# A change to a kernel

A Trainium2 kernel in Tile for eight cores. Each change is traced through the code before it is run; then its result is given, and at the end why.

## The inputs

From the reference program:

~~~python
kernel_name = 'mk_adj_resnorm_d4_adj_128_351ec7'
~~~

The reference program's inputs, by name, type and shape, before any split over the cores:

~~~text
x: bfloat16 [4096, 128]
adj: bfloat16 [4096, 4096]
L0_gnn_W: bfloat16 [128, 128]
L0_gnn_a: bfloat16 [256, 1]
L1_gnn_W0: bfloat16 [3, 128, 256]
L1_gnn_b0: bfloat16 [256]
L1_gnn_W1: bfloat16 [3, 256, 128]
L1_gnn_b1: bfloat16 [128]
L2_gnn_weight: bfloat16 [128, 128]
L2_gnn_att_src: bfloat16 [1, 4, 32]
L2_gnn_att_dst: bfloat16 [1, 4, 32]
L2_gnn_bias: bfloat16 [128]
L3_gnn_W_self: bfloat16 [128, 128]
L3_gnn_W_neigh: bfloat16 [128, 128]
~~~

## The kernel

This version passes the check below. Parts that the changes do not touch are left out, as marked.

~~~python
import concourse.bass as bass
import concourse.tile as tile
from concourse import mybir
from concourse.masks import make_identity
from contextlib import ExitStack
A = mybir.AluOpType
AF = mybir.ActivationFunctionType
AX = mybir.AxisListType
BF = mybir.dt.bfloat16
F32 = mybir.dt.float32
I32 = mybir.dt.int32
RG = [list(range(8))]
EPS = 1e-5
SAFE = 60.0
# ... lines 15 to 68 stand in the diff
    out = outs[0]
    def sync_dep(later, earlier):
        tc.add_manual_dep(later.ins if hasattr(later, "ins") else later, (earlier.ins if hasattr(earlier, "ins") else earlier).name,
                          mybir.DependencyInfo(mybir.DependencyClass.Sync, mybir.DependencyReason.DATA), reason="order")
    es = ExitStack()
    with es:
        man = es.enter_context(ExitStack())
        man.enter_context(tc.manual_schedule())
# ... lines 77 to 91 stand in the diff
        nc.scalar.dma_start(out=a2[:], in_=ins["L0_gnn_a"][:, :].rearrange("(k p) o -> p (k o)", p=128))
        pid = nc.sync.partition_id()
        base = pid * 512
        xo = eP.tile([128, 4, 128], BF, name="xo")
        nc.sync.dma_start(out=xo[:], in_=x[bass.ds(base, 512), :].rearrange("(p b) f -> p b f", b=4))
        adjT = big.tile([128, 32, 512], BF, name="adjT")
        posT = big.tile([128, 32, 512], BF, name="posT")
        adjC = big.tile([128, 32, 512], BF, name="adjC")
        A2 = posT
        adjrow_v = adj[bass.ds(base, 512), :].rearrange("(p b) j -> p b j", b=4)
        rows = [adjC[:, 4 * i:4 * i + 4, :].rearrange("p c f -> p (c f)") for i in range(8)]
        def load_row(i):
            return nc.sync.dma_start(out=rows[i], in_=adjrow_v[:, i // 2, (i % 2) * 2048:(i % 2 + 1) * 2048])
        ident = const.tile([128, 128], BF, name="ident")
        make_identity(nc, ident[:])
        nc.scalar.preload_act_table_set("natural_log_exp_and_others")
        ones_row = const.tile([1, 512], BF, name="ones_row")
        nc.vector.memset(ones_row[:], 1.0)
        zrow = const.tile([1, 128], BF, name="zrow")
        nc.vector.memset(zrow[:], 0.0)
        m32 = const.tile([128, 32], BF, name="m32")
        sel = const.tile([128, 5], F32, name="sel")
        def zero_bank(bank, n):
            nc.tensor.matmul(bank[:, 0:n], zrow[:], ones_row[:, 0:n], start=True, stop=False)
# ... lines 116 to 122 stand in the diff
        exB = const.tile([128, NE], BF, name="exB")
        ex = [t.rearrange("p (r b f) -> p r b f", r=8, b=4) for t in (exA[:, 0:NE], exB[:], exA[:, NE:2 * NE])]
        ev2 = exA.rearrange("p (r b f) -> p r b f", r=8, b=4)
        ev2f = exA32[:].rearrange("p (r b f) -> p r b f", r=8, b=4)
# ... lines 127 to 133 stand in the diff
        for i in range(3):
            load_row(i)
        sem_i = [0]
        def send(dst, src, acq, pat="R p f -> S p R f"):
            s = cc.sems[sem_i[0]]
            sem_i[0] += 1
            inc = cc.remote_dma_broadcast_einops(dst, src, remote_sem=s, repeat=pat)
            cc.wait_inc(s, inc, acquire=[acq])
        tW = tp("tW")
        nc.tensor.transpose(tW[:, 0:128], W[:], ident[:])
        WT = eP.tile([128, 128], BF, name="WT")
        nc.vector.tensor_copy(WT[:], tW[:, 0:128])
        pWa = mm("pWa")
        nc.tensor.matmul(pWa[:, 0:2], WT[:], a2[:], start=True, stop=True)
        wahl = const.tile([128, 4], BF, name="wahl")
        nc.vector.tensor_copy(wahl[:, 0:2], pWa[:, 0:2])
        nc.vector.tensor_tensor(wahl[:, 2:4], pWa[:, 0:2], wahl[:, 0:2], A.subtract)
        tX = tp("tX")
        for b in range(4):
            nc.tensor.transpose(tX[:, b * 128:(b + 1) * 128], xo[:, b, :], ident[:])
        xT = eP.tile([128, 4, 128], BF, name="xT")
        nc.vector.tensor_copy(xT[:].rearrange("p b f -> p (b f)"), tX[:, 0:512])
        pU = mm("pU")
        for b in range(4):
            nc.tensor.matmul(pU[:, b * 4:b * 4 + 4], xT[:, b, :], wahl[:], start=True, stop=True)
        u32 = const.tile([128, 4, 2], F32, name="u32")
        nc.vector.tensor_reduce(u32[:], pU[:, 0:16].rearrange("p (b k t) -> p b t k", b=4, k=2), AX.X, A.add)
# ... lines 161 to 166 left out
        lastU = nc.vector.tensor_tensor(miUv[:, :, :, 1], u32[:], miUv[:, :, :, 0], A.subtract)
        send(evU[:], miU[:], evU[:], "R p b f -> S p R b f")
        nc.vector.tensor_tensor(m32[:], ident[:, 0:32], ident[:, 32:64], A.add)
        nc.vector.tensor_tensor(m32[:], m32[:], ident[:, 64:96], A.add)
        nc.vector.tensor_tensor(m32[:], m32[:], ident[:, 96:128], A.add)
        m4 = m32[:, 0:4].rearrange("p (t k) -> p t k", k=2)
        nc.vector.tensor_tensor(sel[:, 0:2], m4[:, :, 0], m4[:, :, 1], A.add)
        nc.vector.tensor_copy(sel[:, 2:3], m32[:, 4:5])
        nc.vector.tensor_copy(sel[:, 3:5], m32[:, 0:2])
        sync_dep(load_row(3), lastU)
        for i in range(4, 8):
            load_row(i)
        ones_col = const.tile([128, 1], BF, name="ones_col")
        nc.vector.memset(ones_col[:], 1.0)
        epst = const.tile([128, 1], F32, name="epst")
        nc.vector.memset(epst[:], EPS)
        def cload(name, shape, ap, eng=nc.sync):
            t = (wL if name in ("W0", "b0r", "b1r") else const).tile(shape, BF, name=name)
# ... lines 185 to 196 left out
        Ws = cload("Ws", [128, 128], ins["L3_gnn_W_self"][:, :])
        Wn = cload("Wn", [128, 128], ins["L3_gnn_W_neigh"][:, :])
        negc = const.tile([128, 4], F32, name="negc")
        hw = eP.tile([128, 4, 128], F32, name="hw")
        ngs = {}
        def tr_half(i):
            b, hf = i // 2, i % 2
            bs = slice(b * 128, (b + 1) * 128)
            rv = rows[i].rearrange("p (r q k) -> p r k q", r=4, k=4)
            for q in range(2):
                t = tp("tA")
                c0 = hf * 16 + q * 8
                for k in range(8):
                    c = c0 + k
                    nc.tensor.transpose(t[:, k * 128:(k + 1) * 128], rv[:, c // 4 - 4 * hf, c % 4, :], ident[:])
# ... lines 212 to 215 left out
                else:
                    nc.scalar.copy(dst, src)
        def mk(i):
            b, hf = i // 2, i % 2
            bs = slice(b * 128, (b + 1) * 128)
            ng = ngp.tile([128, 16, 128], BF, name="ng", bufs=3)
            ngs[i] = ng
            cs = slice(hf * 16, hf * 16 + 16)
# ... lines 224 to 226 left out
        ngx = tc.sbuf_pool(name="ngp", bufs=1, reuse_waits="tile")
        ngp = ngx.__enter__()
        def l0a_half(i):
            b, hf = i // 2, i % 2
            bs = slice(b * 128, (b + 1) * 128)
            if hf == 0:
                accL[b] = mm(f"acc{b}")
                zero_bank(accL[b], 128)
            acc = accL[b]
            for k in range(16):
# ... lines 237 to 239 left out
                nc.tensor.matmul(o, posU[:, c, :], posT[:, c, bs], start=False, stop=False, tile_position=(0, 32 * t))
            for k in range(16):
# ... lines 242 to 244 left out
                nc.tensor.matmul(o, negU[:, c, :], ngs[i][:, k, :], start=False, stop=(c >= 28), tile_position=(0, 32 * t))
        asbs, pe3s = {}, {}
        def asb_(b):
            asbs[b] = wk.tile([128, 128], F32, name="asb", bufs=2)
            nc.vector.tensor_copy(asbs[b][:], accL[b][:, 0:128])
        def pe3_(b):
            pe3s[b] = mm(f"pe3_{b}")
            nc.tensor.matmul(pe3s[b][:, 0:3], asbs[b][:], sel[:, 0:3], start=True, stop=True)
        def ech(b):
            e3 = wk.tile([128, 3], F32, name="e3")
            nc.scalar.activation(e3[:], pe3s[b][:, 0:3], AF.Copy, scale=0.2)
            e8 = wk.tile([128, 2], F32, name="e8")
            nc.scalar.activation(e8[:], pe3s[b][:, 0:2], AF.Relu, scale=0.8)
            e2t = wk.tile([128, 2], F32, name="e2t")
            nc.gpsimd.tensor_tensor(e2t[:], e3[:, 0:2], e8[:], A.add)
            e2l = e2t[:]
            ec = wk.tile([128, 1], F32, name="ec")
            nc.gpsimd.tensor_scalar(ec[:], e2l[:, 0:1], SAFE, -SAFE, A.min, A.max)
            w1 = wk.tile([128, 1], F32, name="w1")
            nc.scalar.activation(w1[:], ec[:], AF.Exp)
            nc.scalar.activation(mi[0][:, b, 0:128], hw[:, b, :], AF.Copy, scale=w1[:, 0:1])
            nc.scalar.copy(mi[0][:, b, 128:129], w1[:])
            ehl = mi[0][:, b, 130:134].rearrange("p (t k) -> p t k", k=2)
            nc.gpsimd.tensor_copy(ehl[:, :, 0], e2l)
            nc.gpsimd.tensor_tensor(ehl[:, :, 1], e2l, ehl[:, :, 0], A.subtract)
            f2 = wk.tile([128, 2], F32, name="f2")
            nc.gpsimd.tensor_scalar(f2[:, 0:1], e2l[:, 0:1], SAFE, None, A.is_gt)
            nc.gpsimd.tensor_scalar(f2[:, 1:2], e2l[:, 0:1], -SAFE, None, A.is_lt)
            nc.gpsimd.tensor_tensor(mi[0][:, b, 129:130], f2[:, 0:1], f2[:, 1:2], A.add)
            nc.gpsimd.tensor_copy(negc[:, b:b + 1], e3[:, 2:3])
            send(ex[0][:, :, b, :], mi[0][:, b, :], ex[0][:, :, b, :])
# ... lines 276 to 284 left out
        pH = mm("pH")
        for b in range(4):
            nc.tensor.matmul(pH[:, b * 128:(b + 1) * 128], xT[:, b, :], W[:], start=True, stop=True)
        nc.scalar.copy(hw[:].rearrange("p b f -> p (b f)"), pH[:])
# ... lines 289 to 319 left out
        ngx.__exit__(None, None, None)
        def prod(acc, src, width=128, pre=False, after=None, lhs=None, tail=2, flip=True):
            after = after or {}
            def one(b, r, q, st, sp):
                c = 4 * r + q
                a_ = adjT[:, c, b * 128:(b + 1) * 128]
                if flip:
                    return nc.tensor.matmul(acc[b][:, 0:width], a_, src(r, q), start=st, stop=sp)
                return nc.tensor.matmul(acc[b][:, 0:width], src(r, q), a_, start=st, stop=sp)
            first = {}
            for q in range(4 - tail):
                for r in range(8):
                    for b in range(4):
                        m = one(b, r, q, (not pre) and q == 0 and r == 0, False)
                        if r == 0 and b == 0:
                            first[q] = m
                if ("q", q) in after:
                    after["q", q](first[q])
            for b in range(4):
                for q in range(4 - tail, 4):
                    for r in range(8):
                        one(b, r, q, False, q == 3 and r == 7)
                    if (b, q) in after:
                        after[b, q]()
        adjC_v = adj[:, bass.ds(base, 512)].rearrange("(r p b) m -> p r b m", r=8, b=4)
        def load_C(rs_, gate):
            for r in rs_:
                d = nc.sync.dma_start(out=adjC[:, r * 4:(r + 1) * 4, :], in_=adjC_v[:, r, :, :])
                sync_dep(d, gate)
        def square(rs_):
            for r in rs_:
                nc.vector.tensor_tensor(A2[:, r * 4:(r + 1) * 4, :], adjC[:, r * 4:(r + 1) * 4, :], adjC[:, r * 4:(r + 1) * 4, :], A.mult)
        def ln_block(y, dst, mv, rs, b):
            ln_stats(y, mv, b)
            return ln_norm(y, dst, mv, rs, b)
        def ln_stats(y, mv, b):
            st = wk.tile([128, 6], F32, name="st")
            nc.vector.bn_stats(st[:], y)
            nc.vector.bn_aggr(mv[:, b, :], st[:])
        def ln_norm(y, dst, mv, rs, b, eng=None):
            lnv = wk.tile([128, 1], F32, name="lnv")
            nc.scalar.activation(lnv[:], mv[:, b, 1:2], AF.Ln, bias=epst[:, 0:1])
            nc.scalar.activation(rs[:, b:b + 1], lnv[:], AF.Exp, scale=-0.5)
            return (eng or nc.vector).tensor_scalar(dst, y, mv[:, b, 0:1], rs[:, b:b + 1], A.subtract, A.mult)
        def ln_tiles(nm):
            return (const.tile([128, 4, 2], F32, name="mv" + nm), const.tile([128, 4], F32, name="rs" + nm))
        def own_T(src, d, name):
            t = tp("t" + name)
            for b in range(4):
                nc.tensor.transpose(t[:, b * 128:(b + 1) * 128], src(b), ident[:])
            nc.vector.tensor_copy(d[:], t[:, 0:512])
        accs = [mm(f"n0_{b}") for b in range(4)]
        pden = mm("pden")
        rd = const.tile([128, 4], F32, name="rd")
        flg = const.tile([1, 1], I32, name="flg")
        badb = const.tile([128, 1], BF, name="badb")
        y0 = eP.tile([128, 4, 128], F32, name="y0")
        pden2 = mm("pden2")
        pdv = pden2[:, 0:8].rearrange("p (b k) -> p b k", k=2)
        dsb = eP.tile([128, 512], F32, name="dsb")
        def den_mm(q):
            if q == 0:
                zero_bank(pden, 512)
            for r in range(8):
                t = r % 4
                nc.tensor.matmul(pden[32 * t:32 * t + 2, :], ex[0][:, r, q, 128:130], posT[:, 4 * r + q, :],
                                 start=False, stop=(q == 3 and r >= 4), tile_position=(0, 32 * t))
# ... lines 387 to 391 left out
        def derived():
            global_["Wd0"] = Wd0 = wL.tile([128, 256], BF, name="Wd0")
            nc.vector.tensor_tensor(Wd0[:], W0[:, 0, :], W0[:, 2, :], A.subtract)
            global_["W02"] = W02 = wL.tile([128, 256], BF, name="W02")
            nc.vector.tensor_scalar(W02[:], W0[:, 2, :], 2.0, None, A.mult)
            global_["V"] = V = wL.tile([128, 2, 3, 128], BF, name="V")
            nc.vector.tensor_scalar(V[:, :, 0, :], W1[:, :, 2, :], 2.0, None, A.mult)
            nc.vector.tensor_copy(V[:, :, 1, :], W1[:, :, 1, :])
            nc.vector.tensor_tensor(V[:, :, 2, :], W1[:, :, 0, :], W1[:, :, 2, :], A.subtract)
            hm = const.tile([128, 4], BF, name="hm")
            nc.vector.tensor_reduce(hm[:], ident[:].rearrange("p (h k) -> p h k", h=4), AX.X, A.max)
            asd = const.tile([128, 8], BF, name="asd")
            af = const.tile([128, 2], F32, name="af")
            nc.vector.tensor_copy(af[:, 0:1], ats[:])
            nc.vector.tensor_copy(af[:, 1:2], atd[:])
            nc.vector.tensor_scalar(asd[:, 0:4], hm[:], af[:, 0:1], None, A.mult)
            nc.vector.tensor_scalar(asd[:, 4:8], hm[:], af[:, 1:2], None, A.mult)
            pv = mm("pv")
            nc.tensor.matmul(pv[:, 0:8], L2w[:], asd[:], start=True, stop=True)
            tw = tp("tw")
            nc.tensor.transpose(tw[:, 0:128], L2w[:], ident[:])
            global_["HW2"] = HW2 = const.tile([128, 140], BF, name="HW2")
            nc.vector.tensor_copy(HW2[:, 0:128], tw[:, 0:128])
            for k, m_ in enumerate((-0.8, 1.0, 0.2)):
# ... lines 416 to 421 stand in the diff
            nc.scalar.copy(bib[:], pb[:, 0:128])
        global_ = {}
        def exact_attention():
            with tc.sbuf_pool(name="fb", bufs=1) as fb:
                scr = posT[:].rearrange("p c f -> p (c f)").bitcast(F32).rearrange("p (t c m) -> p t c m", t=2, c=8)
                S, T1 = scr[:, 0], scr[:, 1]
                P = fb.tile([128, 8, 512], BF, name="P")
                xf = fb.tile([128, 8, 4, 128], BF, name="xf")
                nc.sync.dma_start(out=xf[:], in_=x[:, :].rearrange("(r p b) f -> p r b f", r=8, b=4))
                ee = fb.tile([128, 2, 32], F32, name="ee")
                exv = exA[:, 0:NE].rearrange("p (c f) -> p c f", f=PW0)
                for t in range(2):
                    nc.vector.tensor_tensor(ee[:, t, :], exv[:, :, 130 + 2 * t], exv[:, :, 131 + 2 * t], A.add)
                i32 = fb.tile([128, 128], F32, name="i32")
                nc.vector.tensor_copy(i32[:], ident[:])
# ... lines 437 to 444 left out
                pA, pB, pC = mm("fpA"), mm("fpB"), mm("fpC")
                def scores(k):
                    At = adjT[:, 8 * k:8 * k + 8, :]
                    eb = [ee[:, t, 8 * k:8 * k + 8].unsqueeze(2).to_broadcast([128, 8, 512]) for t in range(2)]
                    nc.vector.scalar_tensor_tensor(S, At, 0.0, eb[0], A.is_gt, A.mult)
                    nc.vector.scalar_tensor_tensor(T1, At, 0.0, eb[1], A.is_lt, A.mult)
                    nc.vector.tensor_tensor(S, S, T1, A.add)
                    nc.vector.tensor_scalar(T1, At, 0.0, -9e15, A.is_equal, A.mult)
                    nc.vector.tensor_tensor(S, S, T1, A.add)
                for k in range(4):
                    scores(k)
                    dst = mx if k == 0 else dg
                    nc.vector.tensor_reduce(dst[:], S.rearrange("p c m -> p m c"), AX.X, A.max)
# ... lines 458 to 461 left out
                nc.vector.tensor_reduce(m4[:], pA[:].rearrange("p (b j) -> p b j", b=4), AX.X, A.max)
                for b in range(4):
                    nc.vector.tensor_scalar(dg[:, b * 128:(b + 1) * 128], i32[:], m4[:, b:b + 1], None, A.mult)
                nc.tensor.matmul(pA[:], o32[:], dg[:], start=True, stop=True)
                nc.vector.tensor_copy(mx[:], pA[:])
                for k in range(4):
                    scores(k)
                    nc.vector.tensor_tensor(S, S, mx[:].unsqueeze(1).to_broadcast([128, 8, 512]), A.subtract)
                    nc.scalar.activation(P[:], S, AF.Exp)
                    for c in range(8):
                        nc.tensor.matmul(pB[:], obf[:], P[:, c, :], start=(k == 0 and c == 0), stop=(k == 3 and c == 7))
                    nc.vector.tensor_tensor(P[:], P[:], adjT[:, 8 * k:8 * k + 8, :], A.mult)
                    for c in range(8):
                        nc.tensor.matmul(pC[:], xf[:, 2 * k + c // 4, c % 4, :], P[:, c, :], start=(k == 0 and c == 0), stop=(k == 3 and c == 7))
                nc.vector.reciprocal(mx[:], pB[:])
                nc.vector.tensor_tensor(zT[:], pC[:], mx[:], A.mult)
                for b in range(4):
                    nc.tensor.matmul(pA[:, b * 128:(b + 1) * 128], zT[:, b * 128:(b + 1) * 128], W[:], start=True, stop=True)
                nc.vector.tensor_tensor(yx[:].rearrange("p b f -> p (b f)"), yx[:].rearrange("p b f -> p (b f)"), pA[:], A.add)
                nc.vector.memset(rd[:], 0.0)
        def guard():
            bad = wk.tile([128, 4], F32, name="bad")
            nc.vector.tensor_tensor(bad[:], pdv[:, :, 1], negc[:], A.add)
            bad1 = wk.tile([128, 1], F32, name="bad1")
            nc.vector.tensor_reduce(bad1[:], bad[:], AX.X, A.add)
            nc.vector.tensor_copy(badb[:], bad1[:])
            nc.vector.tensor_scalar(rd[:], pdv[:, :, 0], 1e-37, None, A.max)
            nc.vector.reciprocal(rd[:], rd[:])
        def guard2():
            pf = pden2[:, 8:9]
            nc.tensor.matmul(pf[0:1, 0:1], ones_col[:], badb[:], start=True, stop=True)
            nc.vector.tensor_scalar(flg[:], pf[0:1, 0:1], 0.0, None, A.is_gt)
        def take_guard():
            rv = nc.values_load(flg[0:1, 0:1], min_val=0, max_val=1)
            with tc.If(rv > 0):
                exact_attention()
        def dens(first):
            load_C((0, 1, 2, 3), first)
            derived()
            for q in range(4):
# ... lines 502 to 517 stand in the diff
        l1x = tc.sbuf_pool(name="l1", bufs=1, reuse_waits="tile")
        l1 = l1x.__enter__()
        x1T = l1.tile([128, 512], BF, name="x1T")
        Y1T = l1.tile([128, 512], BF, name="Y1T")
        Y2T = l1.tile([128, 512], BF, name="Y2T")
        hT = l1.tile([128, 2, 512], BF, name="hT")
        accs = [mm(f"n1_{b}") for b in range(4)]
# ... lines 525 to 537 stand in the diff
        def q1_2(first):
            load_C((6, 7), first)
            own_T(lambda b: Y1[:, b, 0:128], Y1T, "Y1T")
            for b in range(4):
                phb[b] = mm(f"ph{b}")
                bs = slice(b * 128, (b + 1) * 128)
                for h in range(2):
                    hs = slice(h * 128, (h + 1) * 128)
                    o = phb[b][:, hs]
                    nc.tensor.matmul(o, b0r[:, hs], ones_row[:, 0:128], start=(h == 0), stop=False)
                    nc.tensor.matmul(o, Wd0[:, hs], x1T[:, bs], start=False, stop=False)
                    nc.tensor.matmul(o, W0[:, 1, hs], Y1T[:, bs], start=False, stop=False)
        def fin2a(b):
            bs = slice(b * 128, (b + 1) * 128)
            nc.vector.tensor_copy(Y2T[:, bs], accs2[b][:, 0:128])
        Es = {}
        def fin2b(b):
            bs = slice(b * 128, (b + 1) * 128)
            pv_ = phb[b][:, 0:256].rearrange("p (h m) -> p h m", h=2)
            for h in range(2):
                nc.tensor.matmul(pv_[:, h, :], W02[:, h * 128:(h + 1) * 128], Y2T[:, bs], start=False, stop=(h == 1))
            E = wk.tile([128, 2, 128], F32, name="E")
            nc.scalar.activation(E[:], pv_, AF.Relu, scale=-1.0)
            nc.scalar.activation(E[:], E[:], AF.Exp, scale=-1.0)
            Es[b] = (E, pv_)
        def fin2h(b):
            E, pv_ = Es[b]
            nc.vector.scalar_tensor_tensor(hT[:, :, b * 128:(b + 1) * 128], E[:], -1.0, pv_, A.add, A.max)
        accs3 = [None] * 4
        def fin2c(b):
            bs = slice(b * 128, (b + 1) * 128)
            pt = mm(f"pt{b}")
            for h in range(2):
                nc.tensor.matmul(pt[:, 0:128], hT[:, h, bs], V[:, h, 0, :], start=(h == 0), stop=(h == 1))
            mark[b] = nc.vector.tensor_copy(T2[:, b, 0:128], pt[:, 0:128])
            send(ex[0][:, :, b, 0:128], T2[:, b, 0:128], ex[0][:, :, b, 0:128])
        def pre(k):
            def f(b):
                accs3[b] = mm(f"n{k}_{b}")
                if k == 4:
                    nc.tensor.matmul(accs3[b][:, 0:128], ones_row[:, 0:128], b1r[:], start=True, stop=False)
                for h in range(2):
                    nc.tensor.matmul(accs3[b][:, 0:128], hT[:, h, b * 128:(b + 1) * 128], V[:, h, k - 2, :], start=(h == 0 and k == 3), stop=False)
            return f
        square((3, 4, 5))
        prod(accs2, lambda r, q: ex[2][:, r, q, 0:128], flip=False, after={("q", 1): q1_2,
# ... lines 584 to 595 left out
        square((6, 7))
        accs = list(accs3)
        Q = mi[1]
        def fin3(b, accs=accs):
            mark[b] = nc.vector.tensor_copy(Q[:, b, 0:128], accs[b][:, 0:128])
            send(ex[1][:, :, b, 0:128], Q[:, b, 0:128], ex[1][:, :, b, 0:128])
        prod(accs, lambda r, q: ex[0][:, r, q, 0:128], pre=True, after={
             (0, 3): lambda: fin3(0), (1, 3): lambda: fin3(1), (2, 3): lambda: fin3(2), (3, 3): lambda: fin3(3)})
        pre4 = pre(4)
        for b in range(4):
            pre4(b)
        accs = list(accs3)
        mv1, rs1 = ln_tiles("1")
# ... lines 609 to 614 stand in the diff
            E4 = wk.tile([128, 128], F32, name="E4")
            nc.scalar.activation(E4[:], accs[b][:, 0:128], AF.Relu, scale=-1.0)
            nc.scalar.activation(E4[:], E4[:], AF.Exp, scale=-1.0)
            y = wk.tile([128, 128], F32, name="y")
            nc.vector.scalar_tensor_tensor(y[:], E4[:], -1.0, accs[b][:, 0:128], A.add, A.max)
            y2 = wk.tile([128, 128], F32, name="y2", bufs=4)
            nc.vector.tensor_tensor(y2[:], y[:], x1k[:, b, :], A.add)
            ln_stats(y2[:], mv1, b)
            ys[b] = y2
        def fin4n(b):
            ln_norm(ys[b][:], x2[:, b, :], mv1, rs1, b)
        def fin4b(b):
            t = tp("tx2")
            nc.tensor.transpose(t[:, 0:128], x2[:, b, :], ident[:])
            nc.scalar.copy(x2T[:, b, :], t[:, 0:128])
        def fin4c(b):
            ph = mm("phs")
            nc.tensor.matmul(ph[:, 0:140], x2T[:, b, :], HW2[:], start=True, stop=True)
            pd = mm("pd")
            for h in range(4):
                nc.tensor.matmul(pd[:, h * 128:(h + 1) * 128], vdb[:, h, :], x2T[:, b, :], start=True, stop=True)
# ... lines 636 to 648 stand in the diff
        pds = {}
        def fin4d(b):
            nc.scalar.activation(Dv[:, b], pds[b][:].rearrange("p (h m) -> p h m", h=4), AF.Exp, scale=0.8)
        prod(accs, lambda r, q: ex[1][:, r, q, 0:128], pre=True, after={
             (0, 3): lambda: fin4a(0), (1, 3): lambda: (fin4a(1), fin4n(0)), (2, 3): lambda: (fin4a(2), fin4n(1)),
             (3, 3): lambda: (fin4a(3), fin4b(0), fin4n(2))})
        fin4c(0)
        fin4b(1)
        fin4n(3)
        fin4c(1)
        fin4d(0)
        fin4b(2)
        fin4c(2)
        fin4d(1)
# ... lines 663 to 804 stand in the diff
~~~

## The check

Each version is built for the chip and then run in the instruction-level simulator with its race detector on. The run must end, and the outputs must be finite and agree with the reference within bounds. A version can fail by a data race, a semaphore race, a deadlock, NaN or inf, wrong values, a read of memory that it has not written, or a refusal by the build. The simulator fills memory that was never written with NaN and refuses most reads of bytes that still belong to an earlier tile. Tile gives a tile its slot at its first write; tiles of one tag take their slots in the order in which the code first writes them, while other ready work may be reordered; a deadlock over slots is found when the kernel is built.

## Change 1, to the kernel above

~~~diff
--- before.py
+++ after.py
@@ -15,54 +15,56 @@
 ET = mybir.EngineType
 def input_shard_spec():
     return {}
+NA = 20
 def l2_plan():
-    order = []
-    for k in range(16):
-        order += [(k // 8 * 2, k % 8), (k // 8 * 2 + 1, k % 8)]
-    TG, TA, TT, TP = 1.3, 2.83, 1.135, 4.0
-    dve = act = pool = 0.0
-    act_q = [c for c in order if c[0] % 2 == 1]
-    dve_q = [c for c in order if c[0] % 2 == 0]
-    act_q, extra = act_q[:-1], act_q[-1:]
-    dve_q += extra
+    act_q = [(q, r) for q in (1, 2, 3) for r in range(8)][:NA]
+    dve_q = [(0, r) for r in range(8)] + [(q, r) for q in (1, 2, 3) for r in range(8)][NA:]
+    TG, TA, TT, TP = 1.3, 0.92, 1.14, 4.05
+    end = 41.0
     ev = []
     ready = []
-    act_t = 0.0
-    for c in act_q:
-        act_t += TA
-        ready.append((act_t, c))
-        ev.append((act_t - TA, "GA", c))
-        ev.append((act_t, "den", c, "a"))
+    t = 1.5
+    free = [0.0, 0.0]
+    for i, c in enumerate(act_q):
+        if i % 4 == 0:
+            ev.append((max(0.0, t - 2.5 * (i > 0)), "st", c, i // 4))
+            t += 0.5
+        for k in range(2):
+            ev.append((max(free[k], 1.55) + 0.001 * k, "arg", c, k, i))
+            ev.append((t, "GA", c, k))
+            t += TA
+            free[k] = t
+        ready.append((t, c))
+        ev.append((t + 0.3, "den", c, "a"))
+    dve = pool = 0.0
     left = 32
     pend = []
     while left:
         due = [r for r in ready if r[0] <= dve]
         if pend:
             c, g = pend.pop(0)
-            if pool <= dve and left > 3:
+            if pool <= dve + 1.0 and max(pool, dve) + TP < end:
                 st = max(pool, dve)
                 pool = st + TP
                 ev.append((st, "TP", c))
-                ev.append((pool, "num", c, g))
+                ev.append((pool + 0.3, "num", c, g))
             else:
                 ev.append((dve, "TD", c))
                 dve += TT
-                ev.append((dve, "num", c, g))
+                ev.append((dve + 0.3, "num", c, g))
             left -= 1
         elif due:
-            t, c = due[0]
+            pend.append((due[0][1], "a"))
             ready.remove(due[0])
-            pend.append((c, "a"))
         elif dve_q:
             c = dve_q.pop(0)
             ev.append((dve, "GD", c))
             dve += TG
-            ev.append((dve, "den", c, "d"))
+            ev.append((dve + 0.3, "den", c, "d"))
             pend.append((c, "d"))
         else:
             dve = min(r[0] for r in ready)
-    ev = sorted(ev, key=lambda e: e[0])
-    return ev
+    return sorted(ev, key=lambda e: e[0])
 def kernel(tc, ins, outs):
     nc = tc.nc
     x, adj = ins["x"], ins["adj"]
@@ -77,15 +79,16 @@
         const = es.enter_context(tc.sbuf_pool(name="const", bufs=1))
         big = es.enter_context(tc.sbuf_pool(name="big", bufs=1))
         wk = es.enter_context(tc.sbuf_pool(name="wk", bufs=3))
-        ps = es.enter_context(tc.psum_pool(name="ps", bufs=1))
+        psx = tc.psum_pool(name="ps", bufs=1)
+        PS = [psx.__enter__()]
         wLx = tc.sbuf_pool(name="wl1", bufs=1, reuse_waits="tile")
         wL = wLx.__enter__()
         ePx = tc.sbuf_pool(name="early", bufs=1, reuse_waits="tile")
         eP = ePx.__enter__()
         def mm(name):
-            return ps.tile([128, 512], F32, name=name, tag="mm", bufs=8)
+            return PS[0].tile([128, 512], F32, name=name, tag="mm", bufs=8)
         def tp(name):
-            return ps.tile([128, 1024], BF, name=name, tag="mm", bufs=8)
+            return PS[0].tile([128, 1024], BF, name=name, tag="mm", bufs=8)
         W = const.tile([128, 128], BF, name="W")
         a2 = const.tile([128, 2], BF, name="a2")
         nc.scalar.dma_start(out=W[:], in_=ins["L0_gnn_W"][:, :])
@@ -116,7 +119,7 @@
         evU = const.tile([128, 8, 4, 4], BF, name="evU")
         miU = const.tile([128, 4, 4], BF, name="miU")
         PW0 = 134
-        PW2 = 284
+        PW2 = 292
         NE = 32 * PW0
         exA32 = const.tile([128, 16 * PW2], F32, name="exA")
         exA = exA32[:].bitcast(BF)
@@ -127,7 +130,8 @@
         mi = [const.tile([128, 4, PW0], BF, name=f"mi{i}") for i in range(3)]
         miPf = const.tile([128, 4, PW2 // 2], F32, name="miP")
         mi2 = miPf[:].bitcast(BF)
-        W2N = [144, 284, 144, 284]
+        W2N = [144, 292, 292, 292]
+        nc.vector.memset(mi2[:, :, 144:160], 0.0)
         NS = 1 + 4 * 8
         cctx = tc.collective(replica_groups=RG, shared_outs=[evU[:], exA32[:], exB[:], adjC[:, 0:8, :]], sems=NS)
         cc = cctx.__enter__()
@@ -416,6 +420,9 @@
                 nc.vector.tensor_scalar(HW2[:, 128 + 4 * k:132 + 4 * k], pv[:, 0:4], m_, None, A.mult)
             global_["vdb"] = vdb = const.tile([128, 4, 128], BF, name="vdb")
             nc.vector.tensor_copy(vdb[:], pv[:, 4:8].unsqueeze(2).to_broadcast([128, 4, 128]))
+            global_["vdx"] = vdx = const.tile([128, 4, 32], BF, name="vdx")
+            nc.vector.memset(vdx[:], 0.0)
+            nc.vector.tensor_copy(vdx[:, :, 0:2], pv[:, 4:8].unsqueeze(2).to_broadcast([128, 4, 2]))
             pb = mm("pb")
             nc.tensor.matmul(pb[:, 0:128], ones_row[:, 0:128], bir[:], start=True, stop=True)
             global_["bib"] = bib = const.tile([128, 128], F32, name="bib")
@@ -502,16 +509,18 @@
                 den_mm(q)
         mv0, rs0 = ln_tiles("0")
         x1 = mi[1]
+        nc.gpsimd.memset(x1[:, :, 128:129], 1.0)
+        rgd = const.tile([128, 4], F32, name="rgd")
         mark = {}
         def fin0(b):
             nc.vector.scalar_tensor_tensor(y0[:, b, :], accs[b][:, 0:128], rd[:, b:b + 1], yx[:, b, :], A.mult, A.add)
             ln_stats(y0[:, b, :], mv0, b)
         def fin0n(b):
             ln_norm(y0[:, b, :], x1[:, b, 0:128], mv0, rs0, b)
-            send(ex[1][:, :, b, 0:128], x1[:, b, 0:128], ex[1][:, :, b, 0:128])
+            send(ex[1][:, :, b, 0:129], x1[:, b, 0:129], ex[1][:, :, b, 0:129])
         prod(accs, lambda r, q: ex[0][:, r, q, 0:128], after={("q", 1): dens, (0, 3): lambda: (den_sum(), guard()),
              (1, 2): guard2, (1, 3): lambda: (take_guard(), fin0(0), fin0(1), fin0n(0)), (2, 3): lambda: (fin0(2), fin0n(1)), (3, 3): lambda: (fin0(3), fin0n(2), fin0n(3))})
-        Wd0, W02, V, HW2, vdb, bib = (global_[k] for k in ("Wd0", "W02", "V", "HW2", "vdb", "bib"))
+        Wd0, W02, V, HW2, vdb, vdx, bib = (global_[k] for k in ("Wd0", "W02", "V", "HW2", "vdb", "vdx", "bib"))
         x1k = const.tile([128, 4, 128], BF, name="x1k")
         nc.gpsimd.tensor_copy(x1k[:], x1[:, :, 0:128])
         ePx.__exit__(None, None, None)
@@ -525,13 +534,15 @@
         Y1 = mi[2]
         def fin1(b):
             mark[b] = nc.vector.tensor_copy(Y1[:, b, 0:128], accs[b][:, 0:128])
+            nc.vector.tensor_scalar(rgd[:, b:b + 1], accs[b][:, 128:129], 1.0, None, A.max)
             send(ex[2][:, :, b, 0:128], Y1[:, b, 0:128], ex[2][:, :, b, 0:128])
         def q1_1(first):
             load_C((4, 5), first)
             own_T(lambda b: x1[:, b, 0:128], x1T, "x1T")
         square((0, 1, 2))
-        prod(accs, lambda r, q: ex[1][:, r, q, 0:128], after={("q", 1): q1_1,
+        prod(accs, lambda r, q: ex[1][:, r, q, 0:129], width=129, after={("q", 1): q1_1,
              (0, 3): lambda: fin1(0), (1, 3): lambda: fin1(1), (2, 3): lambda: fin1(2), (3, 3): lambda: fin1(3)})
+        nc.vector.reciprocal(rgd[:], rgd[:])
         accs2 = [mm(f"n2_{b}") for b in range(4)]
         phb = [None] * 4
         T2 = mi[0]
@@ -609,6 +620,7 @@
         x2 = const.tile([128, 4, 128], BF, name="x2")
         x2T = const.tile([128, 4, 128], BF, name="x2T")
         D = const.tile([128, 4, 512], BF, name="D")
+        Mv = const.tile([128, 512], BF, name="Mv")
         Dv = D[:].rearrange("p h (m g) -> p g h m", g=4)
         ys = {}
         def fin4a(b):
@@ -636,13 +648,16 @@
             sc = miPf[:, b, 64:76]
             e12 = wk.tile([128, 12], F32, name="e12")
             nc.scalar.activation(e12[:], ph[:, 128:140], AF.Exp)
-            nc.gpsimd.tensor_copy(sc[:, 0:8], e12[:, 0:8])
             nc.vector.tensor_copy(mi2[:, b, 0:128], ph[:, 0:128])
             if W2N[b] > 144:
-                nc.gpsimd.tensor_scalar(sc[:, 8:12], e12[:, 8:12], -1.0, None, A.mult)
-                nc.gpsimd.tensor_copy(mi2[:, b, 152:156], e12[:, 8:12])
-                nc.vector.tensor_tensor(mi2[:, b, 156:284].rearrange("p (h f) -> p h f", h=4), ph[:, 0:128].rearrange("p (h f) -> p h f", h=4),
+                p16 = mi2[:, b, 144:160].rearrange("p (h k) -> p h k", k=4)
+                nc.gpsimd.tensor_copy(mi2[:, b, 160:164], e12[:, 8:12])
+                nc.gpsimd.tensor_copy(p16[:, :, 0], e12[:, 4:8])
+                nc.gpsimd.tensor_scalar(p16[:, :, 2], mi2[:, b, 160:164], -1.0, None, A.mult)
+                nc.gpsimd.tensor_tensor(p16[:, :, 1], e12[:, 4:8], p16[:, :, 0], A.subtract)
+                nc.vector.tensor_tensor(mi2[:, b, 164:292].rearrange("p (h f) -> p h f", h=4), ph[:, 0:128].rearrange("p (h f) -> p h f", h=4),
                                         e12[:, 8:12].unsqueeze(2).to_broadcast([128, 4, 32]), A.mult)
+            nc.gpsimd.tensor_copy(sc[:, 0:8], e12[:, 0:8])
             w_ = W2N[b]
             send(ev2f[:, :, b, 0:w_ // 2], miPf[:, b, 0:w_ // 2], ev2f[:, :, b, 0:w_ // 2])
             pds[b] = pd
@@ -663,142 +678,185 @@
         fin4b(3)
         fin4c(3)
         fin4d(2)
+        pdx = mm("pdx")
+        nc.tensor.matmul(pdx[:], vdx[:].rearrange("p h k -> p (h k)"), x2T[:].rearrange("p b f -> p (b f)"), start=True, stop=True)
         fin4d(3)
+        nc.scalar.activation(Mv[:].rearrange("p (m g) -> p g m", g=4), pdx[:].rearrange("p (g m) -> p g m", g=4), AF.Exp, scale=0.8)
         x2b = const.tile([128, 4, 128], F32, name="x2b")
         l1x.__exit__(None, None, None)
         wLx.__exit__(None, None, None)
         l2 = es.enter_context(tc.sbuf_pool(name="l2", bufs=1, reuse_waits="tile"))
-        pdn = mm("pdn")
-        pnm = mm("pnm")
-        pfx = mm("pfx")
+        psx.__exit__(None, None, None)
+        ps2x = tc.psum_pool(name="ps2", bufs=1, reuse_waits="tile")
+        ps2 = ps2x.__enter__()
+        pdn, pnm, pfx, pst = (ps2.tile([128, 512], F32, name=n) for n in ("pdn", "pnm", "pfx", "pst"))
+        pair = [ps2.tile([128, 1024], F32, name=f"pair{k}") for k in range(2)]
         ev = l2_plan()
-        pe_ev = [e for e in ev if e[1] in ("den", "num")]
-        dens_ = [e for e in pe_ev if e[1] == "den"]
-        nums = [e for e in pe_ev if e[1] == "num"]
+        dens_ = [e for e in ev if e[1] == "den"]
+        nums = [e for e in ev if e[1] == "num"]
         fixes = [e for e in dens_ if e[3] == "a"]
+        stc = [e[2] for e in ev if e[1] == "arg" and e[3] == 0]
         pn_first = [True]
         Gs, Ts = {}, {}
-        Gb = [l2.tile([128, 4, 512], BF, name=f"G{i}") for i in range(6)]
+        Gb = [l2.tile([128, 4, 512], BF, name=f"G{i}") for i in range(5)]
         Tb = [l2.tile([128, 4, 512], BF, name=f"T{i}") for i in range(5)]
+        St = l2.tile([128, NA, 128], BF, name="St")
         nc.gpsimd.tensor_tensor(x2b[:], x2[:], bib[:].unsqueeze(1).to_broadcast([128, 4, 128]), A.add)
-        if True:
-            for e in ev:
-                q, r = e[2]
-                c = 4 * r + q
-                sc = ev2f[:, r, q, 64:76]
-                if e[1] in ("GA", "GD"):
-                    G = Gb[len(Gs) % len(Gb)]
-                    Gs[c] = G[:]
+        def newG(c):
+            if c not in Gs:
+                Gs[c] = Gb[len(Gs) % len(Gb)][:]
+            return Gs[c]
+        for e in ev:
+            q, r = e[2]
+            c = 4 * r + q
+            sc = ev2f[:, r, q, 64:76]
+            if e[1] == "st":
+                i0 = 4 * e[3]
+                grp = stc[i0:i0 + 4]
+                for j, (q_, r_) in enumerate(grp):
                     for h in range(4):
-                        if e[1] == "GD":
-                            nc.vector.tensor_scalar(G[:, h, :], D[:, h, :], sc[:, h:h + 1], sc[:, 4 + h:5 + h], A.max, A.mult)
-                        else:
-                            nc.scalar.activation(G[:, h, :], D[:, h, :], AF.Relu, scale=sc[:, 4 + h:5 + h], bias=sc[:, 8 + h:9 + h])
-                elif e[1] in ("TD", "TP"):
-                    Tt = Tb[len(Ts) % len(Tb)]
-                    Ts[c] = Tt
-                    (nc.gpsimd if e[1] == "TP" else nc.vector).tensor_tensor(
-                        Tt[:], Gs[c], A2[:, c, :].unsqueeze(1).to_broadcast([128, 4, 512]), A.mult)
-                elif e[1] == "den":
-                    first, last = e is dens_[0], e is dens_[-1]
-                    adC = adjC[:, c, :].rearrange("p (m g) -> p g m", g=4)
-                    Gv = Gs[c].rearrange("p h (m g) -> p g h m", g=4)
+                        nc.tensor.matmul(pst[32 * h:32 * h + 32, j * 128:(j + 1) * 128], ev2[:, r_, q_, 144 + 4 * h:176 + 4 * h], ident[:],
+                                         start=True, stop=True, tile_position=(0, 32 * h))
+                n = len(grp)
+                nc.scalar.copy(St[:, i0:i0 + n, :], pst[:, 0:n * 128].rearrange("p (c f) -> p c f", f=128))
+            elif e[1] == "arg":
+                for h in (2 * e[3], 2 * e[3] + 1):
+                    nc.tensor.matmul(pair[e[3]][:, (h % 2) * 512:(h % 2 + 1) * 512], St[32 * h:32 * h + 4, e[4], :], Mv[32 * h:32 * h + 4, :],
+                                     start=True, stop=True, tile_position=(32 * h, 0))
+            elif e[1] == "GA":
+                G = newG(c)
+                nc.scalar.activation(G[:, 2 * e[3]:2 * e[3] + 2, :], pair[e[3]][:].rearrange("p (h m) -> p h m", h=2), AF.Relu)
+            elif e[1] == "GD":
+                G = newG(c)
+                for h in range(4):
+                    nc.vector.tensor_scalar(G[:, h, :], D[:, h, :], sc[:, h:h + 1], sc[:, 4 + h:5 + h], A.max, A.mult)
+            elif e[1] in ("TD", "TP"):
+                Tt = Tb[len(Ts) % len(Tb)]
+                Ts[c] = Tt
+                (nc.gpsimd if e[1] == "TP" else nc.vector).tensor_tensor(
+                    Tt[:], Gs[c], A2[:, c, :].unsqueeze(1).to_broadcast([128, 4, 512]), A.mult)
+            elif e[1] == "den":
+                first, last = e is dens_[0], e is dens_[-1]
+                adC = adjC[:, c, :].rearrange("p (m g) -> p g m", g=4)
+                Gv = Gs[c].rearrange("p h (m g) -> p g h m", g=4)
+                for g in range(4):
+                    for t in range(4):
+                        nc.tensor.matmul(pdn[32 * t:32 * t + 32, g * 128:(g + 1) * 128].rearrange("p (h m) -> p h m", h=4),
+                                         adC[:, g, 32 * t:32 * t + 32], Gv[:, g, :, 32 * t:32 * t + 32],
+                                         start=(first and g == 0), stop=(last and g == 3), tile_position=(0, 32 * t))
+                if e[3] == "a":
+                    A2v = A2[:, c, :].rearrange("p (m g) -> p g m", g=4)
                     for g in range(4):
-                        for t in range(4):
-                            nc.tensor.matmul(pdn[32 * t:32 * t + 32, g * 128:(g + 1) * 128].rearrange("p (h m) -> p h m", h=4),
-                                             adC[:, g, 32 * t:32 * t + 32], Gv[:, g, :, 32 * t:32 * t + 32],
-                                             start=(first and g == 0), stop=(last and g == 3), tile_position=(0, 32 * t))
-                    if e[3] == "a":
-                        A2v = A2[:, c, :].rearrange("p (m g) -> p g m", g=4)
-                        for g in range(4):
-                            nc.tensor.matmul(pnm[:, g * 128:(g + 1) * 128], A2v[:, g, :], ev2[:, r, q, 156:284], start=pn_first[0], stop=False)
-                            pn_first[0] = False
-                            nc.tensor.matmul(pfx[:, g * 4:g * 4 + 4], adC[:, g, :], ev2[:, r, q, 152:156],
-                                             start=(e is fixes[0] and g == 0), stop=(e is fixes[-1] and g == 3))
-                else:
-                    last = e is nums[-1]
-                    Tv = Ts[c][:].rearrange("p h (m g) -> p g h m", g=4)
-                    for g in range(4):
-                        for h in range(4):
-                            nc.tensor.matmul(pnm[:, g * 128 + h * 32:g * 128 + h * 32 + 32], Tv[:, g, h, :], ev2[:, r, q, h * 32:h * 32 + 32],
-                                             start=pn_first[0], stop=(last and g == 3 and h == 3))
-                            pn_first[0] = False
+                        nc.tensor.matmul(pnm[:, g * 128:(g + 1) * 128], A2v[:, g, :], ev2[:, r, q, 164:292], start=pn_first[0], stop=False)
+                        pn_first[0] = False
+                        nc.tensor.matmul(pfx[:, g * 4:g * 4 + 4], adC[:, g, :], ev2[:, r, q, 160:164],
+                                         start=(e is fixes[0] and g == 0), stop=(e is fixes[-1] and g == 3))
+            else:
+                last = e is nums[-1]
+                Tv = Ts[c][:].rearrange("p h (m g) -> p g h m", g=4)
+                for g in range(4):
+                    for h in range(4):
+                        nc.tensor.matmul(pnm[:, g * 128 + h * 32:g * 128 + h * 32 + 32], Tv[:, g, h, :], ev2[:, r, q, h * 32:h * 32 + 32],
+                                         start=pn_first[0], stop=(last and g == 3 and h == 3))
+                        pn_first[0] = False
         mv2, rs2 = ln_tiles("2")
         x3 = const.tile([128, 4, 128], BF, name="x3")
         sx = const.tile([128, 4, 128], F32, name="sx")
         Z = mi[2]
-        nc.gpsimd.memset(Z[:, :, 128:129], 1.0)
-        zs = {}
         dm = wk.tile([128, 16, 32], F32, name="dm", bufs=1)
         den = wk.tile([128, 16], F32, name="den", bufs=1)
-        def z_den(k):
-            ks, kd = slice(8 * k, 8 * k + 8), slice(256 * k, 256 * k + 256)
-            nc.vector.tensor_tensor(dm[:, ks, :], pdn[:, kd].rearrange("p (k m) -> p k m", m=32), m32[:].unsqueeze(1).to_broadcast([128, 8, 32]), A.mult)
-            nc.vector.tensor_reduce(den[:, ks], dm[:, ks, :], AX.X, A.add)
-            nc.vector.tensor_tensor(den[:, ks], den[:, ks], pfx[:, ks], A.add)
-            nc.vector.reciprocal(den[:, ks], den[:, ks])
-        def z_a(g):
-            z = wk.tile([128, 128], F32, name="z", bufs=4)
-            nc.vector.tensor_tensor(z[:].rearrange("p (h f) -> p h f", h=4), pnm[:, g * 128:(g + 1) * 128].rearrange("p (h f) -> p h f", h=4),
-                                    den[:, g * 4:g * 4 + 4].unsqueeze(2).to_broadcast([128, 4, 32]), A.mult)
-            nc.vector.tensor_tensor(z[:], z[:], x2b[:, g, :], A.add)
-            ln_stats(z[:], mv2, g)
-            zs[g] = z
+        zz = wk.tile([128, 16, 32], F32, name="zz", bufs=1)
+        zv = zz[:].rearrange("p (g h) f -> p g (h f)", g=4)
+        H = [slice(0, 8), slice(8, 16)]
+        def z_dm(k):
+            nc.vector.tensor_tensor(dm[:, H[k], :], pdn[:, 256 * k:256 * k + 256].rearrange("p (k m) -> p k m", m=32), m32[:].unsqueeze(1).to_broadcast([128, 8, 32]), A.mult)
+        def z_mul(k):
+            nc.vector.tensor_tensor(zz[:, H[k], :], pnm[:, 256 * k:256 * k + 256].rearrange("p (k f) -> p k f", f=32),
+                                    den[:, H[k]].unsqueeze(2).to_broadcast([128, 8, 32]), A.mult)
+        def z_add(k):
+            nc.vector.tensor_tensor(zv[:, 2 * k:2 * k + 2, :], zv[:, 2 * k:2 * k + 2, :], x2b[:, 2 * k:2 * k + 2, :], A.add)
+        sts = {}
+        def z_bn(g):
+            sts[g] = wk.tile([128, 6], F32, name="zst", bufs=4)
+            nc.vector.bn_stats(sts[g][:], zv[:, g, :])
+        def z_ag(g):
+            nc.vector.bn_aggr(mv2[:, g, :], sts[g][:])
+        def z_rs(k):
+            sl = slice(2 * k, 2 * k + 2)
+            lnv = wk.tile([128, 2], F32, name="lnv2")
+            nc.scalar.activation(lnv[:], mv2[:, sl, 1], AF.Ln, bias=epst[:, 0:1])
+            nc.scalar.activation(rs2[:, sl], lnv[:], AF.Exp, scale=-0.5)
         def z_n(g):
-            ln_norm(zs[g][:], x3[:, g, :], mv2, rs2, g)
+            nc.vector.tensor_scalar(x3[:, g, :], zv[:, g, :], mv2[:, g, 0:1], rs2[:, g:g + 1], A.subtract, A.mult)
         def z_b(g):
-            t = tp("tx3")
+            pr = pair[g % 2]
+            t = pr[:, 0:512].bitcast(BF)
             nc.tensor.transpose(t[:, 0:128], x3[:, g, :], ident[:])
             x3T = wk.tile([128, 128], BF, name="x3T")
             nc.scalar.copy(x3T[:], t[:, 0:128])
-            pz = mm("pz")
-            nc.tensor.matmul(pz[:, 0:128], x3T[:], Wn[:], start=True, stop=True)
-            nc.tensor.matmul(pz[:, 128:256], x3T[:], Ws[:], start=True, stop=True)
-            zs[g] = pz
+            nc.tensor.matmul(pr[:, 512:640], x3T[:], Wn[:], start=True, stop=True)
+            nc.tensor.matmul(pr[:, 640:768], x3T[:], Ws[:], start=True, stop=True)
         def z_c(g):
-            nc.scalar.copy(Z[:, g, 0:128], zs[g][:, 0:128])
-            send(ex[1][:, :, g, 0:129], Z[:, g, 0:129], ex[1][:, :, g, 0:129])
+            nc.scalar.copy(Z[:, g, 0:128], pair[g % 2][:, 512:640])
+            send(ex[1][:, :, g, 0:128], Z[:, g, 0:128], ex[1][:, :, g, 0:128])
         def z_d(g):
-            nc.vector.tensor_tensor(sx[:, g, :], zs[g][:, 128:256], x3[:, g, :], A.add)
-        z_den(0)
-        z_a(0)
-        z_den(1)
+            nc.vector.tensor_tensor(sx[:, g, :], pair[g % 2][:, 640:768], x3[:, g, :], A.add)
+        z_dm(0)
+        z_dm(1)
+        nc.vector.tensor_reduce(den[:, H[0]], dm[:, H[0], :], AX.X, A.add)
+        nc.vector.tensor_reduce(den[:, H[1]], dm[:, H[1], :], AX.X, A.add)
+        nc.vector.tensor_tensor(den[:], den[:], pfx[:, 0:16], A.add)
+        nc.vector.reciprocal(den[:], den[:])
+        z_mul(0)
+        z_mul(1)
+        z_add(0)
+        z_add(1)
+        z_bn(0)
+        z_bn(1)
+        z_ag(0)
+        z_ag(1)
+        z_rs(0)
+        z_bn(2)
+        z_bn(3)
+        z_ag(2)
+        z_ag(3)
         z_n(0)
         z_b(0)
-        z_a(1)
+        z_n(1)
+        z_rs(1)
         z_c(0)
-        z_a(2)
-        z_n(1)
         z_b(1)
-        z_a(3)
+        z_d(0)
         z_n(2)
         z_c(1)
         z_b(2)
+        z_d(1)
         z_n(3)
         z_c(2)
         z_b(3)
         z_c(3)
-        for g in range(4):
-            z_d(g)
+        z_d(2)
+        z_d(3)
+        ps2x.__exit__(None, None, None)
+        PS[0] = es.enter_context(tc.psum_pool(name="ps3", bufs=1, reuse_waits="tile"))
         accs = [mm(f"n5_{b}") for b in range(4)]
         mv3, rs3 = ln_tiles("3")
         O = mi[0]
         ov = out[:, :].rearrange("(r p b) f -> p r b f", r=8, b=4)
         exo = adjC[:, 0:8, :].rearrange("p c f -> p (c f)").rearrange("p (r b f) -> p r b f", r=8, b=4)
         def fin5(b):
-            rg = wk.tile([128, 1], F32, name="rg")
-            nc.vector.tensor_scalar(rg[:], accs[b][:, 128:129], 1.0, None, A.max)
-            nc.vector.reciprocal(rg[:], rg[:])
             y = wk.tile([128, 128], F32, name="y2", bufs=4)
-            nc.vector.scalar_tensor_tensor(y[:], accs[b][:, 0:128], rg[:, 0:1], sx[:, b, :], A.mult, A.add)
+            nc.vector.scalar_tensor_tensor(y[:], accs[b][:, 0:128], rgd[:, b:b + 1], sx[:, b, :], A.mult, A.add)
             ln_stats(y[:], mv3, b)
             ys[b] = y
         def fin5n(b):
-            ln_norm(ys[b][:], O[:, b, 0:128], mv3, rs3, b)
+            last = ln_norm(ys[b][:], O[:, b, 0:128], mv3, rs3, b)
             send(exo[:, :, b, :], O[:, b, 0:128], exo[:, :, b, :])
-            if b % 2 == 1:
-                nc.sync.dma_start(out=ov[:, :, b - 1:b + 1, :], in_=exo[:, :, b - 1:b + 1, :])
-        prod(accs, lambda r, q: ex[1][:, r, q, 0:129], width=129, after={
+            if b == 3:
+                for k in (1, 3):
+                    d = nc.sync.dma_start(out=ov[:, :, k - 1:k + 1, :], in_=exo[:, :, k - 1:k + 1, :])
+                    sync_dep(d, last)
+        prod(accs, lambda r, q: ex[1][:, r, q, 0:128], after={
              (0, 3): lambda: fin5(0), (1, 3): lambda: (fin5(1), fin5n(0)), (2, 3): lambda: (fin5(2), fin5n(1)),
              (3, 3): lambda: (fin5(3), fin5n(2), fin5n(3))})
         cctx.__exit__(None, None, None)
~~~

### Trace

**Step 1. Diff walk.**
- `l2_plan` is rewritten: 20 chunks go to ACT, 12 to DVE, with new events `st` and `arg`, and `GA` split in two.
- PSUM pool `ps` becomes closable through `psx`.
- `PW2` goes 284 to 292 and `W2N` becomes [144, 292, 292, 292]. `mi2[:, :, 144:160]` is zeroed.
- New tiles include `vdx`, `Mv`, `rgd` and `St`.
- `x1` gets a ones column, and the `ex[1]` send and product widen to 129.
- `fin4c` has a new column layout.
- Layer 2 runs in `ps2` (pdn, pnm, pfx, pst, two pairs). `Gb` drops to 5.
- The z stage is reordered; `ps3` opens for the last product.
- `fin5` uses `rgd`, and the output DMAs move to b == 3.

**Step 2. Column layout.** `exA32` holds 16*292 = 4672 fp32 = 9344 bf16, which is 8*4*292. `ex[2]` ends at 2*4288 = 8576, inside. `sc[:, 0:8]` is bf16 columns 128..143; `p16` is 144..159, then 160..163, then 164..291. Slots k = 0, 1, 2 are written in `fin4c`, and k = 3 comes only from the early memset. For q >= 1 the transpose of head h reads 144+4h..175+4h, at most 187, all sent. q = 0 sends 144 columns: does anything read more? `act_q` holds only q in 1, 2, 3, and `st` and the fix matmuls run for those chunks alone. Closed.

**Step 3. Arithmetic of the new G.** `pst` rows 32h..32h+3 hold e^s high, e^s low, minus e^(0.2s), zero. `vdx` columns 32h and 32h+1 are the head's vector and the rest 0, so `Mv` rows are exp(0.8d), exp(0.8d), 1, 1. The K = 4 matmul gives e^s·D − e^(0.2s), and Relu then gives what the removed `scale`/`bias` form gave. `Mv` column m*4+g matches `Dv`. `pfx` adds the same bf16 value back. The values agree.

**Step 4. Event order, first trips.** `st` 0 is at 1.5, `arg` at 1.55 and 1.551, `GA` at 2.0 and 2.92. `arg`(1, 0) at 2.92 follows `GA`(0, 0); `arg`(1, 1) at 3.841 follows `GA`(0, 1). Group 1: `st` at 6.86, `arg`(4, 0) at 8.44, `GA` at 9.86. `stc` follows i, since the k = 0 arg times rise. The last ACT chunk ends at 40.80.

**Step 5. Is a G buffer overwritten before its last reader is emitted?** With d for DVE chunks and A for ACT chunks, allocations run d0 0, d1 1.3, A0 2.0, d2 3.74, A1 3.84, A2 5.68, d3 7.32, A3 7.52, A4 9.86, d4 10.9, A5 11.7, d5 13.34, A6 13.54, A7 15.38, and so on. With five slots:
- A2 reuses d0, whose last reader is at 1.6.
- A3 reuses A0, multiplied at 5.04.
- A7 at 15.38 reuses A4, whose Pool multiply is at 13.45.
- A8 at 17.72 reuses A5 (15.78); A10 at 21.40 reuses A6 (17.50).
- A14 at 29.26 reuses A11 (25.69); A18 at 37.12 reuses A15 (33.68); A19 at 38.96 reuses d10 (34.15).

Every pair in between also has its readers earlier. The tightest gap is near two units.

**Step 6. T ring, also five.** TP holds a slot from start to start + 4.35. d0 (1.3, num 5.65) is reused by A2 at 8.62. d3 (num 13.75) is reused by A5 at 15.78. A4 (num 17.80) is reused by A7 at 19.36. A6 (num 21.85) is reused by d7 at 22.94. A11 (num 30.04) is reused by A14 at 31.24. d9 (num 34.45) is reused by d11 at 36.12, and d10 (num 38.50) by A19 at 40.80. All nums come first. The count ends at 12 + 20 = 32.

**Step 7. PSUM flags.** The first `pnm` write is num d1 at 4.04, ahead of den A0 at 4.14. Its start clears the bank's bits, so later slices overwrite on first touch, as the PSUM page of the Trainium skill describes. The last den (41.10) and last num (42.24) are both A19, so `stop` falls on the last writes. In `pst` nothing accumulates, so repeated starts lose nothing.

**Step 8. Banks and row tiles.** `ps2` takes 4 + 2*2 = 8 banks. Could two row tiles meet in one bank? Head h writes half h % 2 of `pair[h // 2]`, one bank per head, so each row tile has its own. The skill's PSUM page makes that collision the author's duty, and the `(h % 2) * 512` offset meets it. The full-row transposes in `z_b` come after the `GA` reads of the same banks. The `pst` writes share a row tile and differ by quadrant. An ACT read over two banks is allowed. Row positions 0, 32, 64, 96 match the start partitions of `St` and `Mv`.

**Step 9. Pool change.** `psx` exits after the last readers of its tiles, `pdx` included (`Mv` activation). Eight allocations before `pdx` stands `ph` of chunk 1, whose readers precede it. `ps2` and `ps3` carry `reuse_waits="tile"`, so the first writes should wait for earlier readers. The body of that option is not printed.

**Step 10. z stage.** `z_b(2)` reuses `pair[0]` after `z_c(0)` and `z_d(0)`. `z_b(3)` reuses `pair[1]` after `z_c(1)` and `z_d(1)`. `z_n(2)` follows `z_rs(1)`, which follows `z_ag(3)`. `z_mul` uses `den` after the full reciprocal. Nothing reads early.

**Step 11. Degrees.** `x1[:, :, 128:129]` is set to 1 before any send, so acc column 128 is the row sum of the same `adjT` that the last product uses. `rgd` is max'ed per b and inverted after the loop. Dropping Z's ones column is consistent with width 128.

**Step 12. Remote sends.** The count is 1 + 8*4 = 33 = `NS`. The wider `ev2` write for b = 2 lands over old `ex[0]`/`ex[2]`. A core sends it only after all Q arrived, hence after every peer's `fin3(3)`, which follows that peer's `ex[0]` reads. The moved output DMAs follow the four acquires; `last` precedes them, so no cycle forms.

**Step 13. Space.** `l2` goes from 45056 to 46080 bytes; const grows about 1.9 KB; `zz` replaces `z`. The visible tiles sum near 211,500 of about 212,800 bytes: big 98304, l2 46080, const about 51600, wk about 15500. Several allocations stand in left-out lines, so the total cannot be formed, and nothing printed shows an overflow. This stays a residual doubt.

**Step 14. Weighing.** No certain fault was found. The riskiest new access is a G slot rewritten under the shorter ring; `Gb[len(Gs) % len(Gb)]` with the times of step 5 closes it. Tight SBUF space and the pool handover are the remaining risks. The forecast is a pass.

Verdict before the run: it passes the check (chance of passing: 75 in 100).

### Result

The version passed the check.

## Why change 1 passed

A near version read memory that it had not written, or went out of bounds:

~~~text
concourse.bass_interp.WorkerFailure: Worker process crashed during simulation: 1 (exit code 1), 2 (exit code 1), 3 (exit code 1), 4 (exit code 1), 5 (exit code 1), 6 (exit code 1), 7 (exit code 1), 8 (exit code 1)
Worker 1 raised RuntimeError: Attempt to read data for sbuf tensor St_2096 (id: 170) accessed memory that's uninitialized
(The other workers' errors are in this exception's `raised`, and on stderr.)
~~~

From that version to this one:

~~~diff
--- before.py
+++ after.py
@@ -31,5 +31,5 @@
             t += 0.5
         for k in range(2):
-            ev.append((free[k] + 0.001 * k, "arg", c, k, i))
+            ev.append((max(free[k], 1.55) + 0.001 * k, "arg", c, k, i))
             ev.append((t, "GA", c, k))
             t += TA
~~~

The riskiest place is the first trip of `l2_plan`. Instructions are written in the order of `sorted(ev, key=lambda e: e[0])`, so an event's time decides whether the matmuls on `St` come before the copy that fills it.

For i = 0, `st` stands at 1.5. `max(free[k], 1.55) + 0.001 * k` puts the two `arg` events at 1.55 and 1.551, and the two `GA` events at 2.0 and 2.92. So `nc.scalar.copy(St[:, i0:i0 + n, :], ...)` is written before the first read.

The near version had `free[k] + 0.001 * k` with `free = [0.0, 0.0]`. Its first `arg` events sort at 0.0 and 0.001, ahead of `st`. Tile then sees a read with no earlier writer, and the later copy cannot feed it. The message names `St_2096` as uninitialized. It does not name the instruction, which is likely the first `arg` matmul.

Later groups never needed the floor: group 1 has `st` at 6.86 and `arg` at 8.44, and group 2 has 14.72 and 16.30. The deciding rule is the code's own sort, together with the checker's refusal to read unwritten bytes.

The trace in hindsight. The forecast was right. Step 4 decided it: `st` 0 at 1.5 precedes `arg` at 1.55, though the step never asks what the floor prevents, and step 14 names a G slot as the riskiest access instead. Recounting the plan confirms the G and T ring times in steps 5 and 6. Step 13 rested on left-out allocations and step 9 on the unprinted body of `reuse_waits`; the pass settles both as far as the build and simulator go, but nothing about the chip.

To carry over. When a schedule sorts events by estimated time, compare the first trip's read time with the write that fills its buffer, because initial values such as `free = [0.0, 0.0]` can sort the read first.
